# A change to a kernel

A Trainium2 kernel in raw Bass. Each change is traced through the code before it is run; then its result is given, and at the end why.

## The inputs

From the reference program:

~~~python
kernel_name = 'mk_xattn_ffn_d2_seqx_r4_f63f3b'
~~~

The reference program's inputs, by name, type and shape:

~~~text
x: float32 [32, 128, 256]
ctx_1024: float32 [32, 128, 256]
L0_xattn_Wq: float32 [256, 256]
L0_xattn_bq: float32 [256]
L0_xattn_Wk: float32 [256, 256]
L0_xattn_bk: float32 [256]
L0_xattn_Wv: float32 [256, 256]
L0_xattn_bv: float32 [256]
L0_xattn_Wo: float32 [256, 256]
L0_xattn_bo: float32 [256]
L0_ffn_w_freq_real: float32 [256, 256]
L0_ffn_w_freq_imag: float32 [256, 256]
L0_ffn_bias: float32 [256]
L1_xattn_w_qk: float32 [256, 512]
L1_xattn_b_qk: float32 [512]
L1_xattn_w_value: float32 [256, 256]
L1_xattn_b_value: float32 [256]
L1_xattn_w_off: float32 [256, 128]
L1_xattn_b_off: float32 [128]
L1_xattn_w_attw: float32 [256, 64]
L1_xattn_b_attw: float32 [64]
L1_xattn_w_out: float32 [256, 256]
L1_xattn_b_out: float32 [256]
L1_ffn_w_gate: float32 [768, 256]
L1_ffn_w_up: float32 [768, 256]
L1_ffn_w_down: float32 [256, 768]
~~~

## The kernel

This version passes the check below. Parts that the changes do not touch are left out, as marked.

~~~python
from contextlib import ExitStack
import numpy as np
import concourse.bass as bass
from concourse import mybir
F32 = mybir.dt.float32
BF16 = mybir.dt.bfloat16
I16 = mybir.dt.int16
U32 = mybir.dt.uint32
ALU = mybir.AluOpType
ACT = mybir.ActivationFunctionType
AX = mybir.AxisListType
B, L, D = 32, 128, 256
H, DH = 16, 16
DC = D // 128
NP = 4
TOPK = 4
I = 768
IC = I // 128
WBLK = 32
QUAD = 4
NQ = B // QUAD
GRP = 8
HP = H * NP
PT = 16
HB = HP // PT
ROWS = 3 * 2 * PT
UNITS = 8
JH = L // 2
LN_EPS = 1e-5
# ... lines 30 to 35 stand in the diff
    w = 2 * np.pi * np.outer(t, f) / L
    fwd = np.zeros((L, L))
    fwd[:, :64] = np.cos(w)
    fwd[:, 64] = np.cos(np.pi * t)
    fwd[:, 65:] = np.sin(w[:, 1:])
    swp = np.concatenate([fwd[:, 64:], fwd[:, :64]], 1)
    cos2, sin2 = 2 * np.cos(w).T, 2 * np.sin(w).T
# ... lines 43 to 51 left out
    four = np.stack([np.cos(a), np.sin(a), -np.sin(a), np.cos(a) / D, -np.sin(a) / D])
    four = four.reshape(5, DC, 128, D).transpose(2, 0, 1, 3).astype(np.float32)
# ... lines 54 to 65 left out
    mask = np.zeros((QUAD, H, D + QUAD), np.float32)
# ... lines 67 to 70 left out
    mask = mask.reshape(QUAD * H, D + QUAD)
    col = np.zeros((128, 129), np.float32)
# ... lines 73 to 77 left out
NBIAS = sum(n for _, n in BIASES)
BAT = {}
_o = 0
for _n, _w in BIASES:
    BAT[_n] = _o
    _o += _w
def staggered(engine, n, steps):
    lag = max(k for k, _ in steps)
    head = lag + 2 + (lag % 2)
    turns = max(0, (n - head) // 2)
    def tick(t, parity, peeled):
        for k, step in steps:
            if not peeled or 0 <= t - k < n:
                step(t - k, (parity - k) % 2)
    for t in range(head):
        tick(t, t % 2, True)
    if turns:
        with engine.Fori(0, turns) as i:
            for u in range(2):
                tick(i * 2 + (head + u), u, False)
    for t in range(head + 2 * turns, n + lag):
        tick(t, t % 2, True)
def late(b, k):
    return not isinstance(b, int) or b >= k
def at(b, n=1):
    return bass.ds(b, n) if not isinstance(b, int) else slice(b, b + n)
def build(nc, x, ctx_in, wq, wk, wv, wo, bq, bk, bv, bo, wfr, wfi, bf, wval, bval, woff, boff,
# ... lines 105 to 108 left out
    with ExitStack() as ctx:
        def sem(name):
            return ctx.enter_context(nc.semaphore(name))
        def sb(name, shape, dt=F32, scope=ctx):
            return scope.enter_context(nc.sbuf_tensor(name, shape, dt))
        bank = [ctx.enter_context(nc.psum_tensor(f"bank{i}", [128, 512], F32)) for i in range(8)]
        big = sb("big", [128, 7, 128])
        FWD, SWP, MA, MB, IA, IB, IDN = (big[:, i, :] for i in range(7))
# ... lines 117 to 126 left out
        xn = sb("xn", [128, 2, D])
# ... lines 128 to 148 left out
        dc3, ones3 = small[:, 0, :], small[:, 1, :]
        idn16 = sb("idn16", [128, 128], BF16)
        mask = sb("mask", [QUAD * H, D + QUAD])
        col = sb("col", [128, 129])
        refy, iota = col[:, 0:1], col[:, 1:129]
        bias3 = sb("bias3", [3, NBIAS], BF16)
        after0 = ExitStack()
        sel_place = ExitStack()
        sel_f = sb("sel_f", [ROWS, PT // 2, 2, 128], F32, sel_place)
        sel_place.close()
        parts_place = ExitStack()
        parts = sb("parts", [128, GRP * HB, 3, 2 * PT], BF16, parts_place)
        parts_place.close()
        vz = sb("vz", [128, 2, QUAD, D], F32, after0)
        attT = sb("attT", [128, DC, QUAD * L], F32, after0)
        after0.close()
        wT = sb("wT", [128, 4, DC, D])
        fold = sb("fold", [128, DC, D])
        wl1 = sb("wl1", [128, DC, 3 * HP])
        wval_sb = sb("wval_sb", [128, DC, D])
        wout_sb = sb("wout_sb", [128, DC, D])
        lay0 = ExitStack()
        c_sb = sb("c_sb", [128, B, D], F32, lay0)
        split = ExitStack()
# ... lines 173 to 175 left out
        split.close()
        vhat = sb("vhat", [128, B, D], F32, lay0)
        cst = sb("cst", [128, 2, D], F32, lay0)
        fold_place = ExitStack()
        pqT = sb("pqT", [128, 2, DC, D], F32, fold_place)
        fold_place.close()
        ft_sb = sb("ft_sb", [128, 2, 4, 128], F32, lay0)
# ... lines 183 to 193 stand in the diff
        corr = sb("corr", [128, 4, L], F32, lay0)
        top8 = sb("top8", [128, 4, 8], F32, lay0)
        idx8 = sb("idx8", [128, 4, 8], U32, lay0)
        idxf = sb("idxf", [128, 4, TOPK], F32, lay0)
        w4 = sb("w4", [128, 4, TOPK], F32, lay0)
# ... lines 199 to 204 stand in the diff
        lay0.close()
        lay1 = ExitStack()
        ctx_place = ExitStack()
        rows = sb("rows", [ROWS, HB, NQ, QUAD * L], BF16, ctx_place)
        ctx_place.close()
        sb("ctx_keep", [128, B, D], F32, lay1)
        v_sb = sb("v_sb", [128, B, D], F32, lay1)
# ... lines 212 to 214 left out
        weigh = ExitStack()
        turn = ExitStack()
        cdup = sb("cdup", [128, 2, DC, 128], F32, turn)
        cst1 = sb("cst1", [128, 2, D], F32, turn)
        turn.close()
        ccx = sb("ccx", [128, GRP, 2 * HP], F32, weigh)
        ctx63 = sb("ctx63", [128, DC, B * H], F32, weigh)
        off = sb("off", [128, B, 3 * HP], F32, weigh)
        tx, ty, te, tc, td = (sb(n, [128, GRP, HP], F32, weigh) for n in ("tx", "ty", "te", "tc", "td"))
        ts = sb("ts", [128, 3, GRP * H], F32, weigh)
        weigh.close()
        sample = ExitStack()
        v63m = sb("v63m", [QUAD * H, D], F32, sample)
        w63m = sb("w63m", [QUAD * H, QUAD, L], F32, sample)
        hat = sb("hat", [128, 4, QUAD * L], F32, sample)
        down_b = sb("down_b", [128, 2, QUAD * L], F32, sample)
        down = [down_a[:, 0, :], down_a[:, 1, :], down_b[:, 0, :], down_b[:, 1, :]]
        sample.close()
# ... lines 233 to 239 stand in the diff
        fold_mm, fold_copied = sem("fold_mm"), sem("fold_copied")
        l1_laid = sem("l1_laid")
        bn_done, ln_step, pow_done, ln_ready = sem("bn_done"), sem("ln_step"), sem("pow_done"), sem("ln_ready")
        ctx_staged = sem("ctx_staged")
        xn_ready, ft_done, ft_copied = sem("xn_ready"), sem("ft_done"), sem("ft_copied")
        proj_done, q_copied, v_copied = sem("proj_done"), sem("q_copied"), sem("v_copied")
        prod_done, sab_done = sem("prod_done"), sem("sab_done")
        corr_done, corr_copied, dve_b = sem("corr_done"), sem("corr_copied"), sem("dve_b")
        d4_ready, exp4_done, wrow_done = sem("d4_ready"), sem("exp4_done"), sem("wrow_done")
        wtr_done, wcol_done, what_mm, what_done = sem("wtr_done"), sem("wcol_done"), sem("what_mm"), sem("what_done")
        pa_done, pb_done, inv_done, oT_copied = sem("pa_done"), sem("pb_done"), sem("inv_done"), sem("oT_copied")
        wo_done, x1_done = sem("wo_done"), sem("x1_done")
        xn2_ready, tr2_done, tr2_copied, mm2_done, x2_done = (
            sem("xn2_ready"), sem("tr2_done"), sem("tr2_copied"), sem("mm2_done"), sem("x2_done"))
        stored = sem("stored")
        load_g, deq_step, gw_turned, gw_kept = sem("load_g"), sem("deq_step"), sem("gw_turned"), sem("gw_kept")
        xn4_done, xpeak, xq_ready, xq_turned, xq_kept = (
            sem("xn4_done"), sem("xpeak"), sem("xq_ready"), sem("xq_turned"), sem("xq_kept"))
        peak_col, peak_all, unit_step = sem("peak_col"), sem("peak_all"), sem("unit_step")
        xqs_ready, hid_mm, hid_kept, hid_peak = sem("xqs_ready"), sem("hid_mm"), sem("hid_kept"), sem("hid_peak")
        up_peak, up_round, up_whole = sem("up_peak"), sem("up_round"), sem("up_whole")
        g_round, g_whole, sig_done, sig_round, sig_whole, g2_done, g2_peak = (
            sem("g_round"), sem("g_whole"), sem("sig_done"), sem("sig_round"), sem("sig_whole"), sem("g2_done"), sem("g2_peak"))
        g2_round, o_done, o_peak = sem("g2_round"), sem("o_done"), sem("o_peak")
        o_round, o_whole, down_out, y_done = sem("o_round"), sem("o_whole"), sem("down_out"), sem("y_done")
        ctx1_staged, xn3_ready, tr3_done, tr3_copied = sem("ctx1_staged"), sem("xn3_ready"), sem("tr3_done"), sem("tr3_copied")
        mm3_done, v_kept, off_kept = sem("mm3_done"), sem("v_kept"), sem("off_kept")
        v63_mm, v63_kept = sem("v63_mm"), sem("v63_kept")
        wstep, logit_ready, exp_done = sem("wstep"), sem("logit_ready"), sem("exp_done")
        ccx_ready, w63_ready = sem("ccx_ready"), sem("w63_ready")
        load_sel, sel_ready = sem("load_sel"), sem("sel_ready")
        parts_turned, w63_turned, hi_done, res_done, mid_done, lo_done, w63_kept = (
            sem("parts_turned"), sem("w63_turned"), sem("hi_done"), sem("res_done"), sem("mid_done"), sem("lo_done"), sem("w63_kept"))
        rows_kept = [sem("rows_kept_act"), sem("rows_kept_dve")]
        edge_ready, edge_used = sem("edge_ready"), sem("edge_used")
        down_mm, up_mm, down_done, hat_done, taken = (
            sem("down_mm"), sem("up_mm"), sem("down_done"), sem("hat_done"), sem("taken"))
        attT_copied, out_mm, x3_done, vz_clear, vz_ready = (
            sem("attT_copied"), sem("out_mm"), sem("x3_done"), sem("vz_clear"), sem("vz_ready"))
# ... lines 279 to 284 left out
        def xnorm_sb(b):
            first = (IC * B * L - B * D) + b * D
# ... lines 287 to 289 left out
        def keep_rows(engine, g, u):
            engine.wait_ge(parts_turned, g * 2 + u + 1)
            for n in range(HB):
                out_rows = rows[:, n, at(g * 2 + u), :].rearrange("p o t -> p (o t)")
                if u == 0:
                    nc.scalar.activation(out_rows, bank[n][0:ROWS, :], ACT.Copy).then_inc(rows_kept[0], 1)
# ... lines 296 to 298 left out
        XL = B // 8
        @block.sync
        def _(sp):
            for i in range(8):
                sp.dma_start(x_sb[:, i * XL:(i + 1) * XL, :], xr[:, i * XL:(i + 1) * XL, :]).then_inc(load_x[i], 16)
            for i in range(8):
                sp.dma_start(c_sb[:, i * XL:(i + 1) * XL, :], cr[:, i * XL:(i + 1) * XL, :]).then_inc(load_ctx[i], 16)
# ... lines 306 to 308 left out
            for i in range(8):
                sp.wait_ge(y_done, (i + 1) * XL)
                sp.dma_start(outr[:, i * XL:(i + 1) * XL, :], x_sb[:, i * XL:(i + 1) * XL, :]).then_inc(stored, 16)
            sp.wait_ge(stored, 16 * 8)
        @block.gpsimd
        def _(pool):
# ... lines 315 to 319 left out
            nc.gpsimd.tensor_tensor(bres[:], brow[:], split3[0], ALU.subtract).then_inc(bias_split, 1)
            pool.wait_ge(bias_split, 2)
            nc.gpsimd.tensor_copy(split3[1], bres[:]).then_inc(bias_split, 1)
            pool.wait_ge(bias_split, 3)
            nc.gpsimd.tensor_tensor(split3[2], bres[:], split3[1], ALU.subtract).then_inc(bias_split, 1)
            pool.wait_ge(bias_split, 4)
            pool.dma_start(bias3[:], bpart[:]).then_inc(bias_placed, 16)
            def rstd_pow(n):
                pool.wait_ge(ln_step, 6 * n)
# ... lines 329 to 347 stand in the diff
                nc.gpsimd.tensor_tensor(
                    ab[:, s, 1, :].rearrange("p (h d) -> p h d", h=H),
                    vhat[:, at(b), :].rearrange("p o (h d) -> p (o h) d", h=H),
                    what[:, 1, at(b * H, H)].unsqueeze(2).broadcast_to([128, H, DH]),
                    ALU.mult).then_inc(pb_done, 1)
            pool.wait_ge(what_done, 2)
            staggered(pool, B, [(0, product_b)])
            rstd_pow(2)
            rstd_pow(3)
            def stage_ctx1(b, s):
                if late(b, 2):
                    pool.wait_ge(tr3_done, b - 1)
                nc.gpsimd.tensor_copy(cst1[:, s, :], c_sb[:, at(b), :]).then_inc(ctx1_staged, 1)
            staggered(pool, B, [(0, stage_ctx1)])
            pool.wait_ge(load_sel, 16)
            nc.gpsimd.tensor_copy(sel[:], sel_f[:]).then_inc(sel_ready, 1)
            with pool.Fori(0, B // GRP) as g:
                pool.wait_ge(mid_done, g + 1)
                nc.gpsimd.tensor_tensor(parts[:, :, 2, :], ccx_rows, parts[:, :, 1, :], ALU.subtract).then_inc(lo_done, 1)
# ... lines 367 to 372 left out
            def part_heads(q, c):
                if late(q, 1):
                    pool.wait_ge(taken, (q - 1) * 2 * UNITS + (c + 1) * UNITS)
                for r in range(2):
                    def heads(a):
                        return a[:, :, c * 128:(c + 1) * 128].rearrange("p b (m r d) -> p b m r d", r=2, d=DH)[:, :, :, r, :]
                    nc.gpsimd.tensor_copy(heads(vz[:, r]), heads(v_sb[:, at(q * QUAD, QUAD), :])).then_inc(vz_ready, 1)
            def edge(q):
# ... lines 381 to 383 left out
                nc.gpsimd.tensor_tensor(v63m[:], v63[:, at(q), :].rearrange("p o d -> p (o d)"), mask[:, 0:D], ALU.mult).then_inc(edge_ready, 1)
                nc.gpsimd.tensor_tensor(w63m[:], w63T[:, at(q), :].broadcast_to([QUAD * H, QUAD, L]),
                                        mask[:, D:].unsqueeze(2).broadcast_to([QUAD * H, QUAD, L]), ALU.mult).then_inc(edge_ready, 1)
                part_heads(q, 1)
            edge(0)
            with pool.Fori(1, NQ) as q:
                edge(q)
            rstd_pow(4)
            def all_peak(n):
                pool.wait_ge(peak_col, n + 1)
                nc.gpsimd.partition_all_reduce(unit[:, n, 1:2], unit[:, n, 0:1], 128, bass.bass_isa.ReduceOp.max).then_inc(peak_all, 1)
# ... lines 395 to 402 left out
            with pool.Fori(1, NQ // 2) as i:
# ... lines 404 to 406 left out
            with pool.Fori(0, NQ // 2) as i:
# ... lines 408 to 411 left out
                widen(t, t, 2 * NQ)
            all_peak(3)
            with pool.Fori(1, NQ // 2) as i:
                for u in range(2):
                    widen(i * 2 + u, u, 2 * NQ)
            all_peak(4)
        @block.scalar
# ... lines 419 to 426 stand in the diff
                act.dma_start(brow[:, BAT[name]:BAT[name] + D], src.rearrange("(a n) -> a n", a=1)).then_inc(load_b, 16)
            act.dma_start(brow[:, BAT["boff"]:BAT["boff"] + 2 * HP].rearrange("a (k n) -> a k n", k=2),
# ... lines 429 to 452 stand in the diff
                    act.wait_ge(proj_done, b - 1)
                nc.scalar.activation(ft_sb[:, s].rearrange("p c t -> p (c t)"), bank[s][:], ACT.Copy).then_inc(ft_copied, 1)
            def copy_qv(b, s):
                act.wait_ge(proj_done, b + 1)
                if late(b, 2):
                    act.wait_ge(prod_done, b - 1)
# ... lines 459 to 470 stand in the diff
                act.wait_ge(what_mm, i + 1)
                nc.scalar.activation(what[:, i, :], bank[2 + i][:], ACT.Copy).then_inc(what_done, 1)
            def copy_oT(b, s):
                act.wait_ge(inv_done, b + 1)
                if late(b, 2):
                    act.wait_ge(wo_done, b - 1)
                nc.scalar.activation(oT[:, s].rearrange("p c t -> p (c t)"), bank[4 + s][:, 0:D], ACT.Copy).then_inc(oT_copied, 1)
            staggered(act, B, [(0, copy_oT)])
            def copy_tr2(b, s):
# ... lines 480 to 482 left out
                nc.scalar.activation(tr_sb[:, s].rearrange("p c t -> p (c t)"), bank[s][:, 0:D], ACT.Copy).then_inc(tr2_copied, 1)
            staggered(act, B, [(0, copy_tr2)])
            def copy_tr3(b, s):
# ... lines 486 to 488 left out
                nc.scalar.activation(tr_sb[:, s].rearrange("p c t -> p (c t)"), bank[s][:, 0:D], ACT.Copy).then_inc(tr3_copied, 1)
                cT = bank[s][:, D:].rearrange("p (c t) -> p c t", c=DC)
                nc.scalar.activation(cdup[:, s].rearrange("p c (g j) -> p c g j", g=2),
                                     cT[:, :, JH:].unsqueeze(2).broadcast_to([128, DC, 2, JH]), ACT.Copy).then_inc(tr3_copied, 1)
                nc.scalar.activation(ctx63[:, :, at(b * H, H)], cT[:, :, JH - 1:JH].broadcast_to([128, DC, H]), ACT.Copy).then_inc(tr3_copied, 1)
            def keep_v(b, s):
                act.wait_ge(mm3_done, b + 1)
                nc.scalar.activation(v_sb[:, at(b), :].rearrange("p o d -> p (o d)"), bank[2 + s][:, 0:D], ACT.Copy).then_inc(v_kept, 1)
            staggered(act, B, [(0, copy_tr3), (1, keep_v)])
            for q in range(NQ):
                act.wait_ge(v63_mm, q + 1)
                nc.scalar.activation(v63[:, q, :], bank[4 + q % 2][0:QUAD * H, 0:D], ACT.Copy).then_inc(v63_kept, 1)
            act.wait_ge(sel_ready, 1)
            act.wait_ge(v63_mm, NQ)
            def part_act(g):
                act.wait_ge(logit_ready, g + 1)
                nc.scalar.activation(te[:], te[:], ACT.Exp).then_inc(exp_done, 1)
# ... lines 506 to 508 left out
                nc.scalar.activation(parts[:, :, 0, :], ccx_rows, ACT.Copy).then_inc(hi_done, 1)
                act.wait_ge(res_done, g + 1)
                nc.scalar.activation(parts[:, :, 1, :], ccx_rows, ACT.Copy).then_inc(mid_done, 1)
# ... lines 512 to 516 left out
            for u in range(2):
                nc.scalar.activation(w63T[:].rearrange("p (g u) t -> p g u t", u=2)[:, :, u, :],
                                     bank[0][u * QUAD * H:(u + 1) * QUAD * H, :].rearrange("p (g t) -> p g t", t=L), ACT.Copy).then_inc(w63_kept, 1)
# ... lines 520 to 532 left out
            def keep_attT(q, c):
# ... lines 534 to 536 left out
                nc.scalar.activation(attT[:, c, :], bank[4 + c][:], ACT.Copy).then_inc(attT_copied, 1)
# ... lines 538 to 541 left out
            def keep_xq(b, s):
                act.wait_ge(xq_turned, b + 1)
                nc.scalar.activation(xqT[:, :, at_seq(b)], bank[s][:, 0:D].rearrange("p (c t) -> p c t", c=DC),
                                     ACT.Copy, bias=-MAGIC).then_inc(xq_kept, 1)
            staggered(act, B, [(0, keep_xq)])
            act.wait_ge(xq_kept, B)
            def keep_gate(t):
                for oc in range(IC):
                    act.wait_ge(hid_mm, t * IC + oc + 1)
                    nc.scalar.activation(wide[:, oc, at_tokens(t)], bank[2 + oc][:], ACT.Copy).then_inc(hid_kept, 1)
            with act.Fori(0, NQ) as t:
                keep_gate(t)
            def round_gate(t, s):
                g = wide[:, :, at_piece(t)]
                nc.scalar.activation(g, g, ACT.Identity, scale=unit[:, 1, 3:4], bias=unit[:, 7, 0:1]).then_inc(g_round, 1)
            def whole_gate(t, s):
                act.wait_ge(g_round, t + 1)
                g = wide[:, :, at_piece(t)]
                nc.scalar.activation(g, g, ACT.Copy, bias=-MAGIC).then_inc(g_whole, 1)
            def sigmoid(t, s):
# ... lines 562 to 564 left out
                nc.scalar.activation(sig[:, s], wide[:, :, at_piece(t)], ACT.Sigmoid, scale=unit[:, 1, 2:3]).then_inc(sig_done, 1)
            def round_sigmoid(t, s):
                act.wait_ge(sig_done, t + 1)
                nc.scalar.activation(sig[:, s], sig[:, s], ACT.Copy, scale=65536.0, bias=MAGIC).then_inc(sig_round, 1)
            act.wait_ge(unit_step, 1 + 2 * 5)
            staggered(act, 2 * NQ, [(0, round_gate), (2, whole_gate), (5, round_sigmoid), (4, sigmoid)])
            def round_up(t, s):
                if late(t, 2):
                    act.wait_ge(o_done, t - 1)
                for oc in range(IC):
                    act.wait_ge(hid_mm, (2 * NQ + t) * IC + oc + 1)
                    nc.scalar.activation(ups[:, s, oc, :], bank[2 + oc][:], ACT.Identity,
                                         scale=unit[:, 2, 3:4], bias=unit[:, 7, 0:1]).then_inc(up_round, 1)
            def round_g2(t, s):
                if isinstance(t, int) and t == 0:
                    act.wait_ge(unit_step, 1 + 4 * 5)
                g = wide[:, :, at_tokens(t)]
                nc.scalar.activation(g, g, ACT.Identity, scale=unit[:, 3, 3:4], bias=unit[:, 7, 0:1]).then_inc(g2_round, 1)
            act.wait_ge(unit_step, 1 + 3 * 5)
            staggered(act, NQ, [(0, round_up), (0, round_g2)])
            def round_o(b, s):
                if late(b, 2):
                    act.wait_ge(o_whole, b - 1)
                nc.scalar.activation(hid[:, 2 + s], wide[:, :, at_seq(b)], ACT.Identity, scale=unit[:, 4, 3:4], bias=unit[:, 7, 0:1]).then_inc(o_round, 1)
            act.wait_ge(unit_step, 1 + 5 * 5)
            staggered(act, B, [(0, round_o)])
# ... lines 591 to 605 stand in the diff
                for kc in range(DC):
                    for n, (w, m) in enumerate(terms):
                        for c in range(DC):
                            last = mm(bank[4 + i][:, kc * D:(kc + 1) * D], w[:, c, kc * 128:(kc + 1) * 128], m[:, c, :],
                                      start=(n == 0 and c == 0), stop=(n == 1 and c == DC - 1))
                last.then_inc(fold_mm, 1)
            pe.wait_ge(fold_copied, 2)
            for ncn in range(DC):
                for i, m in enumerate((CD, NSD)):
                    for c in range(DC):
# ... lines 616 to 652 stand in the diff
                if i >= 2:
                    pe.wait_ge(gw_kept, i - 1)
                for k in range(4):
                    w, c, oc, width = blocks[i * 4 + k]
# ... lines 657 to 667 stand in the diff
            last.then_inc(wtr_done, 1)
            pe.wait_ge(wcol_done, 1)
            for i, m in enumerate((FWD, SWP)):
                mm(bank[2 + i][:], m, wcol[:], start=True, stop=True).then_inc(what_mm, 1)
            def inverse(b, s):
                pe.wait_ge(pa_done, b + 1)
                pe.wait_ge(pb_done, b + 1)
                if late(b, 2):
                    pe.wait_ge(oT_copied, b - 1)
                for c in range(DC):
                    mm(bank[4 + s][:, c * 128:(c + 1) * 128], ab[:, s, 0, c * 128:(c + 1) * 128], IA, start=True, stop=False)
                    last = mm(bank[4 + s][:, c * 128:(c + 1) * 128], ab[:, s, 1, c * 128:(c + 1) * 128], IB, start=False, stop=True)
                last.then_inc(inv_done, 1)
            def project_out(b, s):
# ... lines 682 to 684 left out
                mm(bank[6 + s][:, 0:D], ones3, bias3[:, BAT["bo"]:BAT["bo"] + D], start=True, stop=False)
                for c in range(DC):
                    last = mm(bank[6 + s][:, 0:D], oT[:, s, c, :], wT[:, 3, c, :], start=False, stop=(c == DC - 1))
                last.then_inc(wo_done, 1)
            staggered(pe, B, [(0, inverse), (1, project_out)])
            def turn2(b, s):
# ... lines 691 to 693 left out
                for c in range(DC):
                    last = nc.tensor.transpose(bank[s][:, c * 128:(c + 1) * 128], xn[:, s, c * 128:(c + 1) * 128], IDN)
# ... lines 696 to 726 left out
            pe.wait_ge(l1_laid, 2)
# ... lines 728 to 849 left out
            def down_product(b, s):
# ... lines 851 to 853 left out
                for ic in range(IC):
                    last = mm(bank[s][:, 0:D], hid[:, s, ic, :], wdT[:, ic, :], start=(ic == 0), stop=(ic == IC - 1))
                last.then_inc(down_out, 1)
            pe.wait_ge(up_round, NQ * IC)
            staggered(pe, B, [(0, down_product)])
        @block.vector
        def _(dve):
            V = nc.vector
            def moments(b):
                V.bn_stats(stats[:, at(b), :].rearrange("p o s -> p (o s)"), x_sb[:, at(b), :].rearrange("p o d -> p (o d)")).then_inc(bn_done, 1)
            def ln_finish(n):
# ... lines 865 to 867 left out
                V.tensor_tensor(lnt[:, 0, :], me, mo, ALU.add).then_inc(ln_step, 1)
                V.tensor_tensor(lnt[:, 1, :], me, mo, ALU.subtract).then_inc(ln_step, 1)
                V.tensor_tensor(lnt[:, 2, :], ve, vo, ALU.add).then_inc(ln_step, 1)
                dve.wait_ge(ln_step, k + 2)
                V.scalar_tensor_tensor(lnt[:, 3, :], lnt[:, 1, :], 0.25, lnt[:, 1, :], ALU.mult, ALU.mult).then_inc(ln_step, 1)
                dve.wait_ge(ln_step, k + 4)
                V.scalar_tensor_tensor(lnt[:, 2, :], lnt[:, 2, :], 1.0 / D, lnt[:, 3, :], ALU.mult, ALU.add).then_inc(ln_step, 1)
                dve.wait_ge(ln_step, k + 5)
                V.tensor_scalar(lnt[:, 4, :], lnt[:, 2, :], LN_EPS, None, ALU.add).then_inc(ln_step, 1)
                dve.wait_ge(pow_done, n)
                V.scalar_tensor_tensor(nmr[:], lnt[:, 0, :], -0.5, rstd[:], ALU.mult, ALU.mult).then_inc(ln_ready, 1)
                dve.wait_ge(ln_ready, n)
            def normalise(b, s, ready):
                V.tensor_scalar(xn[:, s, :], x_sb[:, at(b), :].rearrange("p o d -> p (o d)"), rstd[:, at(b)], nmr[:, at(b)],
                                ALU.mult, ALU.add).then_inc(ready, 1)
            for b in range(B):
                if b % XL == 0:
# ... lines 885 to 918 stand in the diff
                normalise(b, s, xn_ready)
            def products(b, s):
                dve.wait_ge(q_copied, b + 1)
                if late(b, 2):
                    dve.wait_ge(sab_done, b - 1)
                q, k = q_sb[:, s, :], bank[2 + s][:, D:2 * D]
                V.tensor_tensor(ab[:, s, 0, :], q, k, ALU.mult)
                V.tensor_tensor(ab[0:64, s, 1, :], q[0:64], k[64:128], ALU.mult)
                V.tensor_tensor(ab[64:128, s, 1, :], q[64:128], k[0:64], ALU.mult).then_inc(prod_done, 1)
# ... lines 928 to 934 stand in the diff
            for k in range(4):
                V.max(top8[:, k, :], corr[:, k, :]).then_inc(dve_b, 1)
            for k in range(4):
                dve.wait_ge(dve_b, 2 + k)
                V.max_index(idx8[:, k, :], top8[:, k, :], corr[:, k, :]).then_inc(dve_b, 1)
            V.tensor_tensor(w4[:], top8[:, :, 0:TOPK], top8[:, :, 0:1].broadcast_to([128, 4, TOPK]), ALU.subtract).then_inc(d4_ready, 1)
            dve.wait_ge(dve_b, 9)
            V.tensor_copy(idxf[:], idx8[:, :, 0:TOPK])
            dve.wait_ge(exp4_done, 1)
            V.tensor_reduce(z4[:, 0, :], w4[:], AX.X, ALU.add).then_inc(dve_b, 1)
            dve.wait_ge(dve_b, 10)
            V.reciprocal(z4[:, 1, :], z4[:, 0, :]).then_inc(dve_b, 1)
            dve.wait_ge(dve_b, 11)
            V.tensor_tensor(w4[:], w4[:], z4[:, 1, :].unsqueeze(2).broadcast_to([128, 4, TOPK]), ALU.mult).then_inc(dve_b, 1)
            for k in range(4):
                dve.wait_ge(dve_b, 12 + k)
                if k:
                    dve.wait_ge(wrow_done, k)
                for i in range(TOPK):
                    last = V.tensor_scalar(hot[:, i, :], iota, idxf[:, k, i:i + 1], w4[:, k, i:i + 1], ALU.is_equal, ALU.mult)
                last.then_inc(dve_b, 1)
                dve.wait_ge(dve_b, 13 + k)
                V.tensor_reduce(wrow[:, k, :], hot[:].rearrange("p i t -> p t i"), AX.X, ALU.add).then_inc(wrow_done, 1)
            def product_a(b, s):
                if late(b, 2):
                    dve.wait_ge(inv_done, b - 1)
                V.tensor_tensor(ab[:, s, 0, :].rearrange("p (h d) -> p h d", h=H),
                                vhat[:, at(b), :].rearrange("p o (h d) -> p (o h) d", h=H),
                                what[:, 0, at(b * H, H)].unsqueeze(2).broadcast_to([128, H, DH]),
                                ALU.mult).then_inc(pa_done, 1)
            def add_x(b, s, done, source, landed):
                dve.wait_ge(done, b + 1)
                xb = x_sb[:, at(b), :].rearrange("p o d -> p (o d)")
                V.tensor_tensor(xb, source[:, 0:D], xb, ALU.add).then_inc(landed, 1)
# ... lines 969 to 974 left out
            dve.wait_ge(v_copied, B)
            staggered(dve, B, [(0, product_a), (2, lambda b, s: add_x(b, s, wo_done, bank[6 + s], x1_done)), (3, moments_of(x1_done))])
# ... lines 977 to 981 left out
            staggered(dve, B, [(0, norm2), (2, lambda b, s: add_x(b, s, mm2_done, bank[2 + s], x2_done)), (3, moments_of(x2_done))])
# ... lines 983 to 987 left out
            def keep_off(b, s):
                dve.wait_ge(mm3_done, b + 1)
                dve.wait_ge(v_kept, b + 1)
                V.tensor_copy(off[:, at(b), :].rearrange("p o n -> p (o n)"), bank[2 + s][:, D:D + 3 * HP]).then_inc(off_kept, 1)
# ... lines 992 to 995 left out
            def sampling_weights(g):
# ... lines 997 to 1003 left out
                def after(k):
                    if k or late(g, 1):
                        dve.wait_ge(wstep, g * NS + k)
                after(0)
                V.tensor_reduce(ts[:, 0, :].rearrange("p (b h) -> p b h", b=GRP), att4, AX.X, ALU.max).then_inc(wstep, 1)
                V.tensor_scalar(tx[:], offx, 0.0, 1.0, ALU.max, ALU.min).then_inc(wstep, 1)
                V.tensor_scalar(ty[:], offy, refy, 0.0, ALU.add, ALU.max).then_inc(wstep, 1)
                after(1)
                V.tensor_tensor(point(te[:]), att4, heads(ts[:, 0, :]), ALU.subtract).then_inc(logit_ready, 1)
                after(2)
                V.tensor_scalar(tx[:], tx[:], 1.0, L / 2.0, ALU.add, ALU.mult).then_inc(wstep, 1)
                after(3)
                V.tensor_scalar(ty[:], ty[:], 1.0, 1.0, ALU.min, ALU.add).then_inc(wstep, 1)
                after(4)
                V.tensor_scalar(tx[:], tx[:], 0.5, None, ALU.subtract).then_inc(wstep, 1)
                after(5)
                V.tensor_scalar(ty[:], ty[:], 1.0, -0.5, ALU.subtract, ALU.mult).then_inc(wstep, 1)
                after(6)
                V.tensor_scalar(td[:], tx[:], -1.0, JH * 1.0, ALU.mult, ALU.add).then_inc(wstep, 1)
                dve.wait_ge(exp_done, g + 1)
                V.tensor_reduce(ts[:, 1, :].rearrange("p (b h) -> p b h", b=GRP), point(te[:]), AX.X, ALU.add).then_inc(wstep, 1)
                after(9)
                V.reciprocal(ts[:, 2, :], ts[:, 1, :]).then_inc(wstep, 1)
                after(10)
                V.tensor_tensor(point(te[:]), point(te[:]), heads(ts[:, 2, :]), ALU.mult).then_inc(wstep, 1)
# ... lines 1029 to 1033 left out
                V.scalar_tensor_tensor(ccx_blocks[:, :, 1, :], blocks(ty[:]), 1.0, blocks(te[:]), ALU.add, ALU.mult).then_inc(wstep, 1)
                after(12)
                V.tensor_tensor(ccx_blocks[:, :, 0, :], ccx_blocks[:, :, 1, :], blocks(tx[:]), ALU.mult).then_inc(ccx_ready, 1)
                V.scalar_tensor_tensor(blocks(tc[:]), blocks(td[:]), 0.0, ccx_blocks[:, :, 1, :], ALU.max, ALU.mult).then_inc(wstep, 1)
                after(13)
                V.tensor_reduce(w63[:, at(g * GRP * H, GRP * H)].rearrange("p (b h) -> p b h", b=GRP), point(tc[:]), AX.X, ALU.add).then_inc(w63_ready, 1)
                dve.wait_ge(hi_done, g + 1)
                V.tensor_tensor(ccx_rows, ccx_rows, parts[:, :, 0, :], ALU.subtract).then_inc(res_done, 1)
# ... lines 1042 to 1122 left out
            def peak_up(t, s):
                for j in range(IC // 2):
                    dve.wait_ge(hid_mm, NQ * IC + t * (IC // 2) + j + 1)
                    V.tensor_reduce(peak[:, 2, at(t * (IC // 2) + j)], bank[2 + s * (IC // 2) + j][:], AX.X, ALU.max,
                                    apply_absolute_value=True).then_inc(up_peak, 1)
# ... lines 1128 to 1182 left out
~~~

## The check

Each version is built for the chip and then run in the instruction-level simulator with its race detector on. The run must end, and the outputs must be finite and agree with the reference within bounds. A version can fail by a data race, a semaphore race, a deadlock, NaN or inf, wrong values, a read of memory that it has not written, or a refusal by the build. The simulator fills memory that was never written with NaN and refuses most reads of bytes that still belong to an earlier tile.

## Change 1, to the kernel above

~~~diff
--- before.py
+++ after.py
@@ -30,6 +30,7 @@
 MAGIC = 1.5 * 2.0 ** 23
 QMAX = 32767.0
 WMAX = 7.0
+DEQ = 2 * 3 * I * D // 128 // B
 def constants():
     t = np.arange(L)
     f = np.arange(L // 2)
@@ -183,11 +184,10 @@
         q_sb = sb("q_sb", [128, 2, D], F32, lay0)
         ab = sb("ab", [128, 2, 2, D], F32, lay0)
         deq = sb("deq", [128, 3, I * D // 128], F32, lay0)
-        dsc = sb("dsc", [128, 3, 3, I * D // 128 // WBLK], F32, lay0)
+        dsc = sb("dsc", [128, 3, DEQ // WBLK], F32, lay0)
+        fnat = sb("fnat", [128, 2, DC, D], F32, lay0)
         setup = ExitStack()
         wnat = sb("wnat", [128, 4, DC, D], F32, setup)
-        fnat = sb("fnat", [128, 2, DC, D], F32, setup)
-        four = sb("four", [128, 5, DC, D], F32, setup)
         onat = sb("onat", [128, DC, 2 * HP], F32, setup)
         setup.close()
         sab = sb("sab", [128, 2, B * H], F32, lay0)
@@ -199,6 +199,9 @@
         z4 = sb("z4", [128, 2, 4], F32, lay0)
         hot = sb("hot", [128, TOPK, L], F32, lay0)
         wrow = sb("wrow", [128, 4, L], F32, lay0)
+        four_place = ExitStack()
+        four = sb("four", [128, 5, DC, D], F32, four_place)
+        four_place.close()
         wcol = sb("wcol", [128, 4 * L], F32, lay0)
         what = sb("what", [128, 2, B * H], F32, lay0)
         oT = sb("oT", [128, 2, DC, 128], F32, lay0)
@@ -233,7 +236,7 @@
         lay1.close()
         load_c, load_x = sem("load_c"), [sem(f"load_x{i}") for i in range(8)]
         load_w, load_ctx, load_b = sem("load_w"), [sem(f"load_ctx{i}") for i in range(8)], sem("load_b")
-        load_f = sem("load_f")
+        load_f, load_l = sem("load_f"), sem("load_l")
         half_set = sem("half_set")
         small_cast, bias_split, bias_placed = sem("small_cast"), sem("bias_split"), sem("bias_placed")
         wt_done, wt_copied = sem("wt_done"), sem("wt_copied")
@@ -329,19 +332,26 @@
                 pool.wait_ge(half_set, 1)
                 nc.gpsimd.tensor_tensor(rstd[:], lnt[:, 4, :], half[:], ALU.pow).then_inc(pow_done, 1)
             rstd_pow(1)
-            pool.wait_ge(load_w, 16 * 8)
+            def stage_ctx(b, s):
+                if late(b, 2):
+                    pool.wait_ge(ft_done, b - 1)
+                nc.gpsimd.tensor_copy(cst[:, s, :], c_sb[:, at(b), :]).then_inc(ctx_staged, 1)
+            def stage_pairs(first, last):
+                for i in range(-(-first * 2 // XL), last * 2 // XL):
+                    pool.wait_ge(load_ctx[i], 16)
+                with pool.Fori(first, last) as k:
+                    for u in range(2):
+                        stage_ctx(k * 2 + u, u)
+            pool.wait_ge(load_ctx[0], 16)
+            for b in range(2):
+                stage_ctx(b, b)
+            stage_pairs(1, 4)
+            stage_pairs(4, 8)
+            stage_pairs(8, B // 2)
+            pool.wait_ge(load_l, 16 * 6)
             ov = onat[:].rearrange("p c (n k) -> p c k n", k=2)
             nc.gpsimd.tensor_copy(wl1[:, :, 0:HP], ov[:, :, 0, :]).then_inc(l1_laid, 1)
             nc.gpsimd.tensor_copy(wl1[:, :, HP:2 * HP], ov[:, :, 1, :]).then_inc(l1_laid, 1)
-            def stage_ctx(b, s):
-                if isinstance(b, int):
-                    pool.wait_ge(load_ctx[b // XL], 16)
-                if late(b, 2):
-                    pool.wait_ge(ft_done, b - 1)
-                nc.gpsimd.tensor_copy(cst[:, s, :], c_sb[:, at(b), :]).then_inc(ctx_staged, 1)
-            for i in range(8):
-                pool.wait_ge(load_ctx[i], 16)
-            staggered(pool, B, [(0, stage_ctx)])
             def product_b(b, s):
                 if late(b, 2):
                     pool.wait_ge(inv_done, b - 1)
@@ -419,8 +429,6 @@
         def _(act):
             act.dma_start(big[:], c_big).then_inc(load_c, 16)
             act.dma_start(small_f[:], c_small).then_inc(load_c, 16)
-            act.dma_start(col[:], c_col).then_inc(load_c, 16)
-            act.dma_start(mask[:], c_mask).then_inc(load_c, 16)
             for i, w in enumerate((wq, wk, wv, wo)):
                 act.dma_start(wnat[:, i], w.rearrange("(c p) d -> p c d", p=128)).then_inc(load_w, 16)
             for name, src in (("bq", bq), ("bk", bk), ("bv", bv), ("bo", bo), ("bf", bf), ("bval", bval), ("bout", bout)):
@@ -429,24 +437,21 @@
                           boff.rearrange("(a n k) -> a k n", a=1, k=2),
                           allow_slow_non_contiguous=True).then_inc(load_b, 16)
             act.dma_start(brow[:, BAT["batt"]:BAT["batt"] + HP], batt.rearrange("(a n) -> a n", a=1)).then_inc(load_b, 16)
-            act.dma_start(onat[:], woff.rearrange("(c p) n -> p c n", p=128)).then_inc(load_w, 16)
-            act.dma_start(wl1[:, :, 2 * HP:], watt.rearrange("(c p) n -> p c n", p=128)).then_inc(load_w, 16)
-            act.dma_start(wval_sb[:], wval.rearrange("(c p) n -> p c n", p=128)).then_inc(load_w, 16)
-            act.dma_start(wout_sb[:], wout.rearrange("(c p) n -> p c n", p=128)).then_inc(load_w, 16)
+            act.dma_start(deq[:, 0].rearrange("p (c d) -> p c d", d=D), wgate.rearrange("(c p) d -> p c d", p=128)).then_inc(load_g, 16)
+            act.dma_start(deq[:, 1].rearrange("p (c d) -> p c d", d=D), wup.rearrange("(c p) d -> p c d", p=128)).then_inc(load_g, 16)
+            act.dma_start(deq[:, 2].rearrange("p (c d) -> p c d", d=I), wdown.rearrange("(c p) d -> p c d", p=128)).then_inc(load_g, 16)
+            act.dma_start(col[:], c_col).then_inc(load_l, 16)
+            act.dma_start(mask[:], c_mask).then_inc(load_l, 16)
+            act.dma_start(onat[:], woff.rearrange("(c p) n -> p c n", p=128)).then_inc(load_l, 16)
+            act.dma_start(wl1[:, :, 2 * HP:], watt.rearrange("(c p) n -> p c n", p=128)).then_inc(load_l, 16)
+            act.dma_start(wval_sb[:], wval.rearrange("(c p) n -> p c n", p=128)).then_inc(load_l, 16)
+            act.dma_start(wout_sb[:], wout.rearrange("(c p) n -> p c n", p=128)).then_inc(load_l, 16)
             act.dma_start(four[:], c_four).then_inc(load_f, 16)
             act.dma_start(fnat[:, 0], wfr.rearrange("(c p) n -> p c n", p=128)).then_inc(load_f, 16)
             act.dma_start(fnat[:, 1], wfi.rearrange("(c p) n -> p c n", p=128)).then_inc(load_f, 16)
-            act.dma_start(deq[:, 0].rearrange("p (c d) -> p c d", d=D), wgate.rearrange("(c p) d -> p c d", p=128)).then_inc(load_g, 16)
-            act.dma_start(deq[:, 1].rearrange("p (c d) -> p c d", d=D), wup.rearrange("(c p) d -> p c d", p=128)).then_inc(load_g, 16)
-            act.dma_start(deq[:, 2].rearrange("p (c d) -> p c d", d=I), wdown.rearrange("(c p) d -> p c d", p=128)).then_inc(load_g, 16)
             for i in range(4):
                 act.wait_ge(wt_done, i + 1)
                 nc.scalar.activation(wT[:, i], bank[i][:].rearrange("p (c o) -> p c o", c=DC), ACT.Copy).then_inc(wt_copied, 1)
-            for i in range(2):
-                act.wait_ge(fold_mm, i + 1)
-                nc.scalar.activation(pqT[:, i], bank[4 + i][:].rearrange("p (c o) -> p c o", c=DC), ACT.Copy).then_inc(fold_copied, 1)
-            act.wait_ge(fold_mm, 3)
-            nc.scalar.activation(fold[:], bank[6][:].rearrange("p (c o) -> p c o", c=DC), ACT.Copy).then_inc(fold_copied, 1)
             def copy_ft(b, s):
                 act.wait_ge(ft_done, b + 1)
                 if late(b, 2):
@@ -459,12 +464,17 @@
                 nc.scalar.activation(q_sb[:, s, :], bank[2 + s][:, 0:D], ACT.Copy).then_inc(q_copied, 1)
                 nc.scalar.activation(vhat[:, at(b), :].rearrange("p o d -> p (o d)"), bank[4 + s][:, 0:D], ACT.Copy).then_inc(v_copied, 1)
             staggered(act, B, [(0, copy_ft), (1, copy_qv)])
+            for i in range(2):
+                act.wait_ge(fold_mm, i + 1)
+                nc.scalar.activation(pqT[:, i], bank[4 + i][:].rearrange("p (c o) -> p c o", c=DC), ACT.Copy).then_inc(fold_copied, 1)
+            act.wait_ge(d4_ready, 1)
+            nc.scalar.activation(w4[:], w4[:], ACT.Exp).then_inc(exp4_done, 1)
+            act.wait_ge(fold_mm, 3)
+            nc.scalar.activation(fold[:], bank[6][:].rearrange("p (c o) -> p c o", c=DC), ACT.Copy).then_inc(fold_copied, 1)
             for i in range(9):
                 act.wait_ge(gw_turned, i + 1)
                 nc.scalar.activation((wgT, wuT, wdT)[i // 3][:].rearrange("p c o -> p (c o)")[:, (i % 3) * 512:(i % 3 + 1) * 512],
                                      bank[6 + i % 2][:], ACT.Copy).then_inc(gw_kept, 1)
-            act.wait_ge(d4_ready, 1)
-            nc.scalar.activation(w4[:], w4[:], ACT.Exp).then_inc(exp4_done, 1)
             act.wait_ge(wtr_done, 1)
             nc.scalar.activation(wcol[:], bank[1][:], ACT.Copy).then_inc(wcol_done, 1)
             for i in range(2):
@@ -591,15 +601,50 @@
         @block.tensor
         def _(pe):
             mm = nc.tensor.matmul
-            pe.wait_ge(load_c, 64)
-            pe.wait_ge(load_w, 16 * 8)
+            pe.wait_ge(load_c, 32)
+            pe.wait_ge(load_w, 16 * 4)
             for i in range(4):
                 for oc in range(DC):
                     for dc in range(DC):
                         last = nc.tensor.transpose(bank[i][:, dc * D + oc * 128:dc * D + oc * 128 + 128],
                                                    wnat[:, i, oc, dc * 128:(dc + 1) * 128], IDN)
                 last.then_inc(wt_done, 1)
+            pe.wait_ge(wt_copied, 4)
+            pe.wait_ge(small_cast, 2)
+            pe.wait_ge(bias_placed, 16)
+            def transform(b, s):
+                pe.wait_ge(xn_ready, b + 1)
+                pe.wait_ge(ctx_staged, b + 1)
+                if late(b, 2):
+                    pe.wait_ge(ft_copied, b - 1)
+                for c in range(DC):
+                    mm(bank[s][:, c * 128:(c + 1) * 128], xn[:, s, c * 128:(c + 1) * 128], FWD, start=True, stop=True)
+                for c in range(DC):
+                    last = mm(bank[s][:, D + c * 128:D + (c + 1) * 128], cst[:, s, c * 128:(c + 1) * 128], FWD,
+                              start=True, stop=True)
+                last.then_inc(ft_done, 1)
+            def project(b, s):
+                pe.wait_ge(ft_copied, b + 1)
+                if late(b, 2):
+                    pe.wait_ge(prod_done, b - 1)
+                    pe.wait_ge(v_copied, b - 1)
+                mm(bank[2 + s][:], dc3, bias3[:, BAT["bq"]:BAT["bq"] + 2 * D], start=True, stop=False)
+                for i in range(2):
+                    for c in range(DC):
+                        mm(bank[2 + s][:, i * D:(i + 1) * D], ft_sb[:, s, i * DC + c, :], wT[:, i, c, :],
+                           start=False, stop=(i == 1 and c == DC - 1))
+                mm(bank[4 + s][:, 0:D], dc3, bias3[:, BAT["bv"]:BAT["bv"] + D], start=True, stop=False)
+                for c in range(DC):
+                    last = mm(bank[4 + s][:, 0:D], ft_sb[:, s, DC + c, :], wT[:, 2, c, :], start=False, stop=(c == DC - 1))
+                last.then_inc(proj_done, 1)
+            staggered(pe, B, [(0, transform), (1, project)])
+            pe.wait_ge(sab_done, B)
+            for k in range(4):
+                mm(bank[0][:, k * L:(k + 1) * L], sab[:, 0, k * 128:(k + 1) * 128], MA, start=True, stop=False)
+                last = mm(bank[0][:, k * L:(k + 1) * L], sab[:, 1, k * 128:(k + 1) * 128], MB, start=False, stop=True)
+            last.then_inc(corr_done, 1)
             pe.wait_ge(load_f, 48)
+            pe.wait_ge(v_copied, B)
             C_, S_, NS_, CD, NSD = (four[:, k] for k in range(5))
             wr, wi = fnat[:, 0], fnat[:, 1]
             for i, terms in enumerate((((wr, C_), (wi, S_)), ((wi, C_), (wr, NS_)))):
@@ -616,37 +661,8 @@
                         last = mm(bank[6][:, ncn * D:(ncn + 1) * D], pqT[:, i, c, ncn * 128:(ncn + 1) * 128], m[:, c, :],
                                   start=(i == 0 and c == 0), stop=(i == 1 and c == DC - 1))
             last.then_inc(fold_mm, 1)
-            pe.wait_ge(wt_copied, 4)
+            pe.wait_ge(deq_step, 4 * B)
             pe.wait_ge(fold_copied, 3)
-            pe.wait_ge(small_cast, 2)
-            pe.wait_ge(bias_placed, 16)
-            def transform(b, s):
-                pe.wait_ge(xn_ready, b + 1)
-                pe.wait_ge(ctx_staged, b + 1)
-                if late(b, 2):
-                    pe.wait_ge(ft_copied, b - 1)
-                for c in range(DC):
-                    mm(bank[s][:, c * 128:(c + 1) * 128], xn[:, s, c * 128:(c + 1) * 128], FWD, start=True, stop=True)
-                for c in range(DC):
-                    last = mm(bank[s][:, D + c * 128:D + (c + 1) * 128], cst[:, s, c * 128:(c + 1) * 128], FWD,
-                              start=True, stop=True)
-                last.then_inc(ft_done, 1)
-            def project(b, s):
-                pe.wait_ge(ft_copied, b + 1)
-                if late(b, 2):
-                    pe.wait_ge(prod_done, b - 1)
-                    pe.wait_ge(v_copied, b - 1)
-                mm(bank[2 + s][:], dc3, bias3[:, BAT["bq"]:BAT["bq"] + 2 * D], start=True, stop=False)
-                for i in range(2):
-                    for c in range(DC):
-                        mm(bank[2 + s][:, i * D:(i + 1) * D], ft_sb[:, s, i * DC + c, :], wT[:, i, c, :],
-                           start=False, stop=(i == 1 and c == DC - 1))
-                mm(bank[4 + s][:, 0:D], dc3, bias3[:, BAT["bv"]:BAT["bv"] + D], start=True, stop=False)
-                for c in range(DC):
-                    last = mm(bank[4 + s][:, 0:D], ft_sb[:, s, DC + c, :], wT[:, 2, c, :], start=False, stop=(c == DC - 1))
-                last.then_inc(proj_done, 1)
-            staggered(pe, B, [(0, transform), (1, project)])
-            pe.wait_ge(deq_step, 7 * 3)
             blocks = ([(w, c, oc, D) for w in range(2) for c in range(DC) for oc in range(IC)]
                       + [(2, ic, oc, I) for ic in range(IC) for oc in range(DC)])
             for i in range(9):
@@ -657,11 +673,6 @@
                     last = nc.tensor.transpose(bank[6 + i % 2][:, k * 128:(k + 1) * 128],
                                                deq[:, w, oc * width + c * 128:oc * width + (c + 1) * 128], IDN)
                 last.then_inc(gw_turned, 1)
-            pe.wait_ge(sab_done, B)
-            for k in range(4):
-                mm(bank[0][:, k * L:(k + 1) * L], sab[:, 0, k * 128:(k + 1) * 128], MA, start=True, stop=False)
-                last = mm(bank[0][:, k * L:(k + 1) * L], sab[:, 1, k * 128:(k + 1) * 128], MB, start=False, stop=True)
-            last.then_inc(corr_done, 1)
             pe.wait_ge(wrow_done, 4)
             for k in range(4):
                 last = nc.tensor.transpose(bank[1][:, k * 128:(k + 1) * 128], wrow[:, k, :], IDN)
@@ -885,34 +896,37 @@
                     dve.wait_ge(load_x[b // XL], 16)
                 moments(b)
             ln_finish(1)
-            dve.wait_ge(load_c, 64)
+            dve.wait_ge(load_c, 32)
             V.tensor_copy(small[:], small_f[:]).then_inc(small_cast, 1)
             V.tensor_copy(idn16[:], IDN).then_inc(small_cast, 1)
-            dve.wait_ge(load_g, 48)
-            ws = [deq[:, w].rearrange("p (n k) -> p n k", k=WBLK) for w in range(3)]
-            NB_ = I * D // 128 // WBLK
-            def spread(a):
-                return a.unsqueeze(2).broadcast_to([128, NB_, WBLK])
-            for w in range(3):
-                V.tensor_reduce(dsc[:, w, 0, :], ws[w], AX.X, ALU.max, apply_absolute_value=True).then_inc(deq_step, 1)
-            for w in range(3):
-                dve.wait_ge(deq_step, w + 1)
-                V.tensor_scalar(dsc[:, w, 1, :], dsc[:, w, 0, :], 1.0 / WMAX, 1e-12, ALU.mult, ALU.max).then_inc(deq_step, 1)
-            for w in range(3):
-                dve.wait_ge(deq_step, 3 + w + 1)
-                V.reciprocal(dsc[:, w, 2, :], dsc[:, w, 1, :]).then_inc(deq_step, 1)
-            for w in range(3):
-                dve.wait_ge(deq_step, 6 + w + 1)
-                V.tensor_tensor(ws[w], ws[w], spread(dsc[:, w, 2, :]), ALU.mult).then_inc(deq_step, 1)
-            for w in range(3):
-                dve.wait_ge(deq_step, 9 + w + 1)
-                V.tensor_scalar(ws[w], ws[w], MAGIC, MAGIC, ALU.add, ALU.subtract).then_inc(deq_step, 1)
-            for w in range(3):
-                dve.wait_ge(deq_step, 12 + w + 1)
-                V.tensor_scalar(ws[w], ws[w], WMAX, -WMAX - 1.0, ALU.min, ALU.max).then_inc(deq_step, 1)
-            for w in range(3):
-                dve.wait_ge(deq_step, 15 + w + 1)
-                V.tensor_tensor(ws[w], ws[w], spread(dsc[:, w, 1, :]), ALU.mult).then_inc(deq_step, 1)
+            def dequantise(b, s):
+                def after(j):
+                    if j or late(b, 1):
+                        dve.wait_ge(deq_step, b * 4 + j)
+                flat = deq[:].rearrange("p w n -> p (w n)")
+                first = (b - s) * (DEQ // 2)
+                w = (flat[:, first:first + DEQ] if isinstance(b, int) else flat[:, bass.ds(first, DEQ)]).rearrange("p (n k) -> p n k", k=WBLK)
+                peaks, scale, inverse = (dsc[:, j, :] for j in range(3))
+                def spread(a):
+                    return a.unsqueeze(2).broadcast_to([128, DEQ // WBLK, WBLK])
+                if s == 0:
+                    if isinstance(b, int) and b == 0:
+                        dve.wait_ge(load_g, 48)
+                    after(0)
+                    V.tensor_reduce(peaks, w, AX.X, ALU.max, apply_absolute_value=True).then_inc(deq_step, 1)
+                    after(1)
+                    V.tensor_scalar(scale, peaks, 1.0 / WMAX, 1e-12, ALU.mult, ALU.max).then_inc(deq_step, 1)
+                    after(2)
+                    V.reciprocal(inverse, scale).then_inc(deq_step, 1)
+                    after(3)
+                    V.tensor_tensor(w, w, spread(inverse), ALU.mult).then_inc(deq_step, 1)
+                else:
+                    after(0)
+                    V.tensor_scalar(w, w, MAGIC, MAGIC, ALU.add, ALU.subtract).then_inc(deq_step, 1)
+                    after(1)
+                    V.tensor_scalar(w, w, WMAX, -WMAX - 1.0, ALU.min, ALU.max).then_inc(deq_step, 1)
+                    after(2)
+                    V.tensor_tensor(w, w, spread(scale), ALU.mult).then_inc(deq_step, 2)
             def norm0(b, s):
                 if late(b, 2):
                     dve.wait_ge(ft_done, b - 1)
@@ -928,7 +942,8 @@
             def head_sums(b, s):
                 dve.wait_ge(prod_done, b + 1)
                 V.tensor_reduce(sab[:, :, at(b * H, H)], ab[:, s].rearrange("p a (h d) -> p a h d", h=H), AX.X, ALU.add).then_inc(sab_done, 1)
-            staggered(dve, B, [(0, norm0), (2, products), (3, head_sums)])
+            staggered(dve, B, [(0, norm0), (2, products), (3, head_sums), (4, dequantise)])
+            dve.wait_ge(load_l, 16 * 6)
             dve.wait_ge(corr_done, 1)
             V.tensor_copy(corr[:], bank[0][:].rearrange("p (k t) -> p k t", k=4)).then_inc(dve_b, 1)
             dve.wait_ge(dve_b, 1)
~~~

### Trace

1. Hunks in order.
 - `DEQ = 2 * 3 * I * D // 128 // B` = 288.
 - SBUF: `dsc` shrinks to [128,3,9]; `fnat` leaves `setup` for `lay0`; `four` leaves `setup` and goes to `four_place`, after `wrow` and under `wcol`, `what`, `oT`. `setup` keeps `wnat` and `onat`.
 - New semaphore `load_l`.
 - Pool: ctx staging comes first, by `stage_pairs`; the two `wl1` copies from `onat` follow, behind `load_l` 96.
 - Act DMA queue: reordered; six loads count on `load_l`, `load_w` now has 4 loads, `load_c` has 2.
 - Act: fold copies and Exp move behind the `copy_ft`/`copy_qv` loop.
 - PE: transform/project and the correlation precede the folds; `deq_step` target becomes 128.
 - DVE: `load_c` 32; `dequantise` becomes a staggered step with lag 4; wait on `load_l` 96 before the correlation.

2. Dequantisation slices. `deq` has 3·1536 = 4608 floats. For b = 0, s = 0, `first` = 0; for b = 1, s = 1, `first` = 0 again; b = 30 and 31 give 30·144 = 4320, ending at 4608. Sixteen pairs cover everything, and 288/32 = 9 matches `dsc`. Lag 4 gives head 6, 13 turns (t = 6..31) and tail 32..35; the parity handed over equals that of b. All slices are covered once.

3. `deq_step`. An even b adds 4 and an odd b adds 1+1+2 = 4. b = 0 ends at 4; b = 1 waits 4, 5, 6 and ends at 8; b = 2 begins with `after(0)` waiting 8. Every reader of `scale` or `w` waits for its producer, and overwriting `peaks` at b = 2 follows the last `spread(scale)` read. The end is 128, which is `pe.wait_ge(deq_step, 4 * B)`. The increment of 2 on a compute instruction: the Trainium skill overview says compute semaphores increment by 1, so this is a small residual build risk; the counting itself is consistent.

4. Ctx staging. XL = 4. b = 0, 1 wait `load_ctx[0]`. `stage_pairs(1, 4)` waits i = 1 and stages b = 2..7. `stage_pairs(4, 8)` waits i = 2, 3 for b = 8..15. `stage_pairs(8, 16)` waits i = 4..7 for b = 16..31. Each b ≥ 2 waits `ft_done` b−1, so slot b%2 has been consumed. The load wait precedes every read.

5. Could PE, Act and DVE deadlock? PE's main loop needs only `xn_ready`, `ctx_staged`, Act copies and DVE's `prod_done`. The correlation needs `sab_done` 32. The first folds need `load_f` and `v_copied`; Act reaches `fold_mm` after its loop. Act's Exp waits on `d4_ready`, which DVE gives after `corr_done` and `load_l`. PE waits for `fold_copied` 2, given before Exp. The `fold` copy follows Exp, and PE's gw transposes follow `fold_copied` 3. No cycle in the printed lines.

6. PSUM. Folds write banks 4 and 5; `pe.wait_ge(v_copied, B)` closes Act's reads of them. Bank 6 is reused for gw after `fold_copied` 3. Bank 0 takes the correlation after project waited `ft_copied` 32. These are closed.

7. `pqT` lies on `ft_sb` (4096 bytes each). Act writes `pqT` after `fold_mm`, whose matmuls follow the projections on PE; matmuls start and complete in program order, so `ft_sb` is no longer read. `fnat` has its own bytes now, loaded once and read after `load_f` 48.

8. Layout from the start of `setup`, in bytes per partition. `wnat` is 4·2·256·4 = 8192, so [0, 8192). `onat` is 2·128·4 = 1024, so [8192, 9216). After `setup.close()`: `sab` [0, 4096), `corr` [4096, 6144), `top8` to 6272, `idx8` to 6400, `idxf` to 6464, `w4` to 6528, `z4` to 6560, `hot` [6560, 8608), `wrow` [8608, 10656), `four` [10656, 20896). Small alignment padding does not alter the picture.
 - `four` clears `wnat` and `onat`, so the early DMAs do not collide.
 - `wcol` writes over `four` only after Act waited `fold_mm` 3; closed. `what` and `oT` follow.
 - `sab` over `wnat`: PE's transposes are finished before `wt_copied` 4, which precedes the projections that feed `products`; closed.
 - Peak space falls: 20896 against 23552 from `setup`, with `fnat` adding 4096 and `dsc` giving back 1620. Net growth is not positive.

9. `hot` and `wrow` now overlap `onat`: bytes 8192..8608 are in `hot`, 8608..9216 in `wrow`. In the old layout `onat` stood at 8192+4096+10240 = 22528, above all of these. Is the DVE write ordered after Pool's read? Two parties matter.
 - The DMA that fills `onat` counts on `load_l`; DVE's `dve.wait_ge(load_l, 16 * 6)` orders the landing before `hot`. Closed.
 - Pool reads `onat` in `nc.gpsimd.tensor_copy(wl1[:, :, 0:HP], ov[:, :, 0, :]).then_inc(l1_laid, 1)` and its twin.

10. Does any chain carry those reads to DVE? DVE's waits between its staggered loop and the first `hot` write are `load_l`, `corr_done`, its own `dve_b`, and `exp4_done`. `corr_done` comes from PE after transform 31, which needs `ctx_staged` 32. That count is raised by the last staging copy, which stands before the `wl1` copies on Pool. `exp4_done` comes from Act after `fold_mm` 2 and `d4_ready`; the folds wait only on `load_f`, `v_copied` and `fold_copied`. `l1_laid` is waited by PE at `pe.wait_ge(l1_laid, 2)`, after the whole attention part. All lines between DVE's correlation and the `hot` writes are printed.

11. Did the old order hold? There, the `wl1` copies came before the staging on Pool, and the bytes did not overlap. Here both protections are gone: `hot[:, 3, :]` occupies 6560+1536 = [8096, 8608), so the i = 3 `tensor_scalar` at k = 0 already hits `onat`, and `wrow[:, 0, :]` [8608, 9120) hits it next. `load_l` satisfied lets Pool begin its copies and DVE proceed alike; it does not say the copies ended. The Trainium skill states that engines run independently and synchronise only through semaphores, so this write-after-read is unordered.

12. Remaining places. `mask`, `sel` and `wl1` readers come after Pool or PE waits reached behind `load_l`; left-out lines that may wait on `load_c` or `load_w` are not judged.

13. Weighing: counts, slices, banks and the wait graph hold. The `hot`/`wrow` writes against Pool's `onat` reads have no happens-before path on any schedule, though Pool will usually finish early. A race detector that goes by ordering should report it. The forecast is a data race.

Verdict before the run: it fails with a data race (chance of passing: 13 in 100).

### Result

The version failed with a data race.

~~~text
RaceCondition: Single-core race (core 0)
WRITE(hot) without proper synchronization with prior op READ(onat) which is Pool instruction #45, but this WRITE is only synchronized with Pool instructions through #44.
Prior Instruction I-202 :  PL TensorCopy wait:S[load_l]>=96 out=[dt.float32@wl1_set:[[384, 128], [192, 2], [1, 64]]] in=[dt.float32@onat_set:[[256, 128], [2, 128]]]  update:S[l1_laid]++1
Current Instruction I-3623 : DVE TensorScalarPtr out=[dt.float32@hot_set+384:[[512, 128], [1, 128]]] in=[dt.float32@col_set+1:[[129, 128], [1, 128]], dt.float32@idxf_set+3:[[16, 128], [1, 1]], dt.float32@w4_set+3:[[16, 128], [1, 1]]] op0=AluOpType.is_equal reverse0=False op1=AluOpType.mult reverse1=False apply_transpose=False is_tensor_scalar_addr=False is_scalar_tensor_tensor=False is_tensor_tensor_scan=False negate_second_output=False  update:S[dve_b]++1
~~~

## Trying a fix

Steps 9 to 11 found this. The current instruction writes `hot_set+384`, the `hot[:, 3, :]` of step 11; the prior one is the first `wl1` copy, Pool #45, reading `onat`, while DVE is synchronised only through #44. DVE needs `l1_laid` 2, which covers both copies before any `hot` or `wrow` write.

~~~diff
--- before.py
+++ after.py
@@ -945,4 +945,5 @@
             staggered(dve, B, [(0, norm0), (2, products), (3, head_sums), (4, dequantise)])
             dve.wait_ge(load_l, 16 * 6)
+            dve.wait_ge(l1_laid, 2)
             dve.wait_ge(corr_done, 1)
             V.tensor_copy(corr[:], bank[0][:].rearrange("p (k t) -> p k t", k=4)).then_inc(dve_b, 1)
~~~

Both reads of `onat` raise `l1_laid` on completion, so a count of 2 orders them before every later `hot` and `wrow` write. Pool's copies need only the loads, Pool's own earlier steps, DVE's `ln_finish(1)`, which comes before the new wait, and the staging, whose `ft_done` waits do not depend on DVE's correlation part, so no cycle appears. No space or count changes. The remaining risk is a second fault behind this one, in the `four` overlay or in a left-out line that relied on `load_c` or `load_w`. Chance of passing: 84 in 100.

The patched version passed the check.

The run confirms that the added wait closes the reported race and that nothing else fails the check; the patched version was not run on a chip. It cures the fault and keeps the whole change. The wait stands earlier than needed: it gives up the overlap of Pool's `wl1` copies with DVE's work from the `corr` copy to the `w4` scaling. Just before the first write of `hot` would also do.

## Why change 1 failed

The rule that decides the case comes from the message and from the Trainium skill's overview, by which engines run in parallel and meet only through semaphores: a write into bytes that another engine reads must be ordered after that read, by a wait on it or by a chain of waits that starts after it.

Before the change, `onat` lay clear of both buffers, and the `wl1` copies preceded the staging.

A chip has the same unordered access and could build `wl1` from overwritten weights; Pool probably finishes first, not run.

The trace in hindsight. Steps 9 to 11 decided it and hold: the byte layout and the walk along DVE's waits both lead to the reported pair. The `wrow` overlap, named beside it, is covered in the patched version by the same wait.

Step 1 is wrong about one move: `Exp` already stood behind the `copy_ft`/`copy_qv` loop, and the change moves it ahead of the `fold` copy and the `gw_kept` copies. Step 5 uses the new order rightly, so the forecast does not suffer.

The doubt in step 3 about `.then_inc(deq_step, 2)` is settled for the build and the simulator, since the patched version keeps that line. The wait graph of step 5 is likewise borne out there. Step 12 left the lines not printed unjudged, and the passing run shows no fault in them. That Pool "will usually finish early" in step 13 is a guess, not run.

To carry over. When a change shifts where buffers lie, or moves a reader later on its engine, lay out the bytes again and follow the waits of each engine that overwrites them back to the completion of the reads. A wait on the load that filled the buffer does not cover the read.
